# Per-item scatter thresholds for the first three expert row loads, computed from routing counts, and a smaller number of shared-expert halves run ahead

A Trainium2 kernel in raw Bass, reviewed for correctness before it was run.

## The reference

~~~python
import numpy as np
import jax
import jax.numpy as jnp
def _softmax(x, axis=-1):
    return jax.nn.softmax(x, axis=axis)
def _gelu(x):
    return jax.nn.gelu(x, approximate=True)
def _silu(x):
    return jax.nn.silu(x)
def _sigmoid(x):
    return jax.nn.sigmoid(x)
def _layernorm(x, axis=-1, eps=1e-05):
    m = jnp.mean(x, axis=axis, keepdims=True)
    v = jnp.var(x, axis=axis, keepdims=True)
    return (x - m) / jnp.sqrt(v + eps)
def _scatter_add(tgt, idx, src, axis=0):
    return tgt.at[idx].add(src)
def _segment_sum(src, seg, n):
    return jax.ops.segment_sum(src, seg, n)
kernel_name = 'mk_seq_preln_d1_jaxref_r8_9956cf'
def setup_inputs(seed: int=0):
    np.random.seed(seed)
    _w = jnp.asarray
    def _L0_attn_setup():
        import jax, jax.numpy as jnp
        import numpy as np
        NUM_HEADS = 16
        EPS = 1e-06
        def _split_heads(t, h):
            b, s, d = t.shape
            return t.reshape(b, s, h, d // h).transpose(0, 2, 1, 3)
        key = jax.random.key(seed)
        ks = jax.random.split(key, 6)
        b, s, d = (4, 512, 128)
        scale = 1.0 / np.sqrt(d)
        return {'x': jax.random.normal(ks[0], (b, s, d), dtype=jnp.float32), 'wq': jax.random.normal(ks[1], (d, d), dtype=jnp.float32) * scale, 'wk': jax.random.normal(ks[2], (d, d), dtype=jnp.float32) * scale, 'wv': jax.random.normal(ks[3], (d, d), dtype=jnp.float32) * scale, 'wo': jax.random.normal(ks[4], (d, d), dtype=jnp.float32) * scale, 'bo': jnp.zeros((d,), dtype=jnp.float32)}
    _L0_attn_in = _L0_attn_setup()
    def _L0_ffn_setup():
        import jax, jax.numpy as jnp
        import numpy as np
        D_MODEL = 128
        N_EXPERTS = 16
        TOP_K = 2
        EXPERT_DIM = 128
        SHARED_DIM = 256
        B, T = (2, 128)
        key = jax.random.key(seed)
        ks = jax.random.split(key, 7)
        std = 0.02
        return {'x': jax.random.normal(ks[0], (B, T, D_MODEL), dtype=jnp.float32), 'router_w': jax.random.normal(ks[1], (N_EXPERTS, D_MODEL), dtype=jnp.float32) * std, 'gate_up_w': jax.random.normal(ks[2], (N_EXPERTS, D_MODEL, 2 * EXPERT_DIM), dtype=jnp.float32) * std, 'down_w': jax.random.normal(ks[3], (N_EXPERTS, EXPERT_DIM, D_MODEL), dtype=jnp.float32) * std, 'shared_gate_w': jax.random.normal(ks[4], (SHARED_DIM, D_MODEL), dtype=jnp.float32) * std, 'shared_up_w': jax.random.normal(ks[5], (SHARED_DIM, D_MODEL), dtype=jnp.float32) * std, 'shared_down_w': jax.random.normal(ks[6], (D_MODEL, SHARED_DIM), dtype=jnp.float32) * std}
    _L0_ffn_in = _L0_ffn_setup()
    _d = {'L0_attn_x': _L0_attn_in['x'], 'L0_attn_wq': _L0_attn_in['wq'], 'L0_attn_wk': _L0_attn_in['wk'], 'L0_attn_wv': _L0_attn_in['wv'], 'L0_attn_wo': _L0_attn_in['wo'], 'L0_attn_bo': _L0_attn_in['bo'], 'L0_ffn_router_w': _L0_ffn_in['router_w'], 'L0_ffn_gate_up_w': _L0_ffn_in['gate_up_w'], 'L0_ffn_down_w': _L0_ffn_in['down_w'], 'L0_ffn_shared_gate_w': _L0_ffn_in['shared_gate_w'], 'L0_ffn_shared_up_w': _L0_ffn_in['shared_up_w'], 'L0_ffn_shared_down_w': _L0_ffn_in['shared_down_w']}
    _x0 = _d['L0_attn_x']
    _d['L0_attn_x'] = jax.random.normal(jax.random.fold_in(jax.random.key(seed), 1), (16, 256, 128), dtype=_x0.dtype)
    del _x0
    return _d
def reference(L0_attn_x, L0_attn_wq, L0_attn_wk, L0_attn_wv, L0_attn_wo, L0_attn_bo, L0_ffn_router_w, L0_ffn_gate_up_w, L0_ffn_down_w, L0_ffn_shared_gate_w, L0_ffn_shared_up_w, L0_ffn_shared_down_w):
    def _L0_attn_ref(x, wq, wk, wv, wo, bo):
        import jax, jax.numpy as jnp
        import numpy as np
        NUM_HEADS = 16
        EPS = 1e-06
        def _split_heads(t, h):
            b, s, d = t.shape
            return t.reshape(b, s, h, d // h).transpose(0, 2, 1, 3)
        h = NUM_HEADS
        q = _split_heads(x @ wq.T, h)
        k = _split_heads(x @ wk.T, h)
        v = _split_heads(x @ wv.T, h)
        qf = jax.nn.elu(q) + 1.0
        kf = jax.nn.elu(k) + 1.0
        k_sum = jnp.sum(kf, axis=-2)
        denom = jnp.sum(qf * k_sum[:, :, None, :], axis=-1, keepdims=True) + EPS
        kv = jnp.einsum('bhsd,bhse->bhde', kf, v)
        q_kv = jnp.einsum('bhsd,bhde->bhse', qf, kv)
        out = q_kv / denom
        b, _, s, dh = out.shape
        out = out.transpose(0, 2, 1, 3).reshape(b, s, h * dh)
        return out @ wo.T + bo
    def _L0_ffn_ref(x, router_w, gate_up_w, down_w, shared_gate_w, shared_up_w, shared_down_w):
        import jax, jax.numpy as jnp
        import numpy as np
        D_MODEL = 128
        N_EXPERTS = 16
        TOP_K = 2
        EXPERT_DIM = 128
        SHARED_DIM = 256
        B, T = (2, 128)
        Bb, Tt, C = x.shape
        N = Bb * Tt
        E = gate_up_w.shape[0]
        logits = jnp.einsum('btc,ec->bte', x, router_w)
        top_vals, top_idx = jax.lax.top_k(logits, TOP_K)
        gates = jax.nn.sigmoid(top_vals)
        xf = x.reshape(N, C)
        sel = top_idx.reshape(N, TOP_K)
        gw = gates.reshape(N, TOP_K)
        w_full = jnp.zeros((N, E), dtype=x.dtype).at[jnp.arange(N)[:, None], sel].add(gw)
        gu = jnp.einsum('nc,ech->neh', xf, gate_up_w)
        gate, up = jnp.split(gu, 2, axis=-1)
        h = jax.nn.silu(gate) * up
        out_all = jnp.einsum('neh,ehc->nec', h, down_w)
        moe = jnp.einsum('ne,nec->nc', w_full, out_all).reshape(Bb, Tt, C)
        sg = jnp.einsum('btc,sc->bts', x, shared_gate_w)
        su = jnp.einsum('btc,sc->bts', x, shared_up_w)
        shared = jnp.einsum('bts,cs->btc', jax.nn.silu(sg) * su, shared_down_w)
        return moe + shared
    x = L0_attn_x
    x = x + _L0_attn_ref(_layernorm(x, axis=-1), L0_attn_wq, L0_attn_wk, L0_attn_wv, L0_attn_wo, L0_attn_bo)
    x = x + _L0_ffn_ref(_layernorm(x, axis=-1), L0_ffn_router_w, L0_ffn_gate_up_w, L0_ffn_down_w, L0_ffn_shared_gate_w, L0_ffn_shared_up_w, L0_ffn_shared_down_w)
    return x
_drawn_inputs = setup_inputs
def setup_inputs(seed=0):
    import zlib
    import numpy as np
    out = dict(_drawn_inputs(seed))
    spreads = {'L0_attn_bo': (0.0, 0.1)}
    factors = {'L0_attn_wq': 3.425,
     'L0_ffn_router_w': 8.0,
     'L0_ffn_gate_up_w': 8.0,
     'L0_ffn_down_w': 8.0,
     'L0_ffn_shared_gate_w': 6.899,
     'L0_ffn_shared_up_w': 6.837,
     'L0_ffn_shared_down_w': 6.81}
    for name, (base, spread) in spreads.items():
        noise = np.random.default_rng([zlib.crc32(name.encode()), seed]).standard_normal(out[name].shape)
        drawn = base * np.exp(spread * noise) if base else spread * noise
        out[name] = jnp.asarray(drawn.astype(out[name].dtype))
    for name, factor in factors.items():
        out[name] = (out[name] * factor).astype(out[name].dtype)
    return out
~~~

## The kernel before

This version passed the check below.

Parts that the change does not touch are left out, as marked.

~~~python
import concourse.bass as bass
from concourse import mybir
from contextlib import ExitStack
P = 128
D = 128
HEADS = 16
HD = D // HEADS
BATCHES, SEQ = 16, 256
TOKENS = BATCHES * SEQ
EXPERTS, TOP_K = 16, 2
EXP_DIM = 128
SHARED = 256
LN_EPS, ATT_EPS = 1e-5, 1e-6
QUAD = 4
QTOK = QUAD * P
NQ = TOKENS // QTOK
SPQ = QTOK // SEQ
RK = D + HEADS
REGION = TOKENS + P
ROW = D + 2
PAIRS = TOP_K * TOKENS
BLOCKS = PAIRS // P
MAX_ITEMS = BLOCKS + EXPERTS - 1
BODY = 16
TURNS = -(-MAX_ITEMS // BODY)
ITEMS = TURNS * BODY
HALF = 2 * P
HALVES = TOKENS // HALF
AHEAD = 9
WLEAD, YLEAD = 4, 5
SPAN = 144
DONE_FIRST = 16
DUE = {3: (0,), 2: (1,), 1: (2, 3)}
PARTS = 3
PAD_ROWS = 8
YROW = D + 2
T_ROW, T_EXP, T_Y = 0, 1, 2
LAST = [b for b in range(BLOCKS) if b < 4 or b >= BLOCKS - 4 or b % 2 == 1]
C_IDENT, C_TRI, C_MASK = 0, P, 2 * P
C_IOTA = C_MASK + RK
C_BASE = C_IOTA + EXPERTS
C_SLOT = C_BASE + EXPERTS
C_CUM = C_SLOT + 1
C_STRICT = C_CUM + EXPERTS
C_ONE = C_STRICT + EXPERTS
C_BLOCK = C_ONE + EXPERTS
C_ALL = C_BLOCK + BLOCKS
W_Q, W_KV, W_O, W_R = 0, D, 3 * D, 4 * D
W_ALL = 4 * D + EXPERTS
F_EXP = 2 * EXP_DIM + D
F_SG = EXPERTS * F_EXP
F_SU = F_SG + SHARED
F_SD = F_SU + SHARED
F_ALL = F_SD + SHARED // P * D
def preln_block(nc, x, w_att, bo, w_ffn, consts, tokid, out):
    assert BODY % 2 == 0 and P == D == EXP_DIM and BLOCKS % PAD_ROWS == 0
    F32, BF16 = mybir.dt.float32, mybir.dt.bfloat16
    U32, I32 = mybir.dt.uint32, mybir.dt.int32
    ALU, ACT, AX = mybir.AluOpType, mybir.ActivationFunctionType, mybir.AxisListType
    x_v = x.rearrange("(q b p j) c -> q p b (j c)", b=SPQ, p=P, j=2)
    out_v = out.rearrange("(q b p j) c -> q p b (j c)", b=SPQ, p=P, j=2)
    with ExitStack() as ctx:
        def sb(name, shape, dt=F32):
            return ctx.enter_context(nc.sbuf_tensor(name, shape, dt))
        def pb(name, shape):
            return ctx.enter_context(nc.psum_tensor(name, shape, F32))
        def sem(name):
            return ctx.enter_context(nc.semaphore(name))
        routed = nc.dram_tensor("routed", ((EXPERTS + 1) * REGION, ROW), F32, kind="Internal").ap()
        results = nc.dram_tensor("results", (PAIRS, D), F32, kind="Internal").ap()
        res_v = results.rearrange("(q b p j k) c -> q p b (j k c)", b=SPQ, p=P, j=2, k=TOP_K)
        X = sb("X", [P, NQ * QTOK])
        X1 = sb("X1", [P, NQ * QTOK])
        ZT = sb("ZT", [P, NQ * QTOK])
        WA = sb("WA", [P, W_ALL])
        WF = sb("WF", [P, F_ALL])
        CN = sb("CN", [P, C_ALL])
        TOK = sb("TOK", [P, NQ * QUAD * TOP_K], U32)
# ... lines 79 to 90 left out
        ZB = sb("ZB", [P, NQ * QUAD * TOP_K * ROW])
        Z = ZB[:, :].rearrange("p (q t k r) -> p q t k r", q=NQ, t=QUAD, k=TOP_K)
        YL = ZB[:, 0:NQ * TOP_K * QTOK].rearrange("p (q f) -> p q f", q=NQ)
        y_of = ZB[:, 0:NQ * TOP_K * QTOK].rearrange("p (q t k c) -> p q t k c", q=NQ, t=QUAD, k=TOP_K)
        XN = sb("XN", [P, 2, QUAD, D])
        XNT = sb("XNT", [P, 2, QTOK])
# ... lines 97 to 100 left out
        QF = sb("QF", [P, 2, QTOK])
        KF = sb("KF", [P, 2, QUAD, D])
        V = sb("V", [P, 2, QUAD, RK])
        KV = sb("KV", [P, SPQ, RK])
        den = sb("den", [P, QUAD, HEADS])
        rden = sb("rden", [P, QUAD, HEADS])
        att = sb("att", [P, QUAD, D])
        attT = sb("attT", [P, QTOK])
        c_stat = sb("c_stat", [P, QUAD, 6])
        c_mv = sb("c_mv", [P, QUAD, 2])
        c_rs = sb("c_rs", [P, 6, QUAD])
        top = sb("top", [P, QUAD, 8])
        top_i = sb("top_i", [P, QUAD, 8], U32)
        onehot = sb("onehot", [P, QUAD, TOP_K, EXPERTS])
        chosen = sb("chosen", [P, QUAD, EXPERTS], BF16)
        chosen_all = sb("chosen_all", [P, QUAD, EXPERTS], BF16)
        slot = sb("slot", [P, QUAD, EXPERTS])
        slot_k = sb("slot_k", [P, QUAD, TOP_K, EXPERTS])
        ROWS = sb("ROWS", [P, NQ, QUAD, TOP_K], U32)
        gate_e = sb("gate_e", [P, QUAD, TOP_K])
        gate_1 = sb("gate_1", [P, QUAD, TOP_K])
        pad = sb("pad", [P, PAD_ROWS, ROW])
        pad_at = sb("pad_at", [1, EXPERTS], I32)
        cnt_e = sb("cnt_e", [EXPERTS, P])
        ends_a = sb("ends_a", [EXPERTS, 2, P], I32)
        ends_b = sb("ends_b", [EXPERTS, 2, P], I32)
        top_b = sb("top_b", [EXPERTS, P])
        split = sb("split", [EXPERTS, P])
        before = sb("before", [P, EXPERTS])
        before_v = sb("before_v", [P, 2, EXPERTS])
        item = sb("item", [P, 3])
        item_b = sb("item_b", [P, 1])
        item_r = sb("item_r", [P, 2])
        within = sb("within", [P, len(LAST)], BF16)
        table_f = sb("table_f", [P, 3])
        table = sb("table", [1, 3, SPAN], I32)
        done = sb("done", [1, len(LAST)], I32)
        XS = sb("XS", [P, BODY, ROW])
        Y = sb("Y", [P, (BLOCKS + 1) * YROW])
        xhT = attT[:, :].rearrange("p (b a c) -> p b a c", b=2, a=2)
        sg, h = att[:, 0:2, :], att[:, 2:4, :]
        sh_s = [rq[:, :], rk[:, :, :].rearrange("p t c -> p (t c)")]
# ... lines 143 to 170 left out
        s_ones, s_tri, s_bo, s_parts = sem("s_ones"), sem("s_tri"), sem("s_bo"), sem("s_parts")
        a_stats, a_aggr, a_rstd, a_norm = sem("a_stats"), sem("a_aggr"), sem("a_rstd"), sem("a_norm")
        a_ln, a_y, a_n1, a_n2 = sem("a_ln"), sem("a_y"), sem("a_n1"), sem("a_n2")
        a_shift = sem("a_shift")
        c_ln, c_y, c_n1, c_n2 = sem("c_ln"), sem("c_y"), sem("c_n1"), sem("c_n2")
        a_T, a_xT, a_q, a_kv = sem("a_T"), sem("a_xT"), sem("a_q"), sem("a_kv")
        a_rk, a_ek, a_rq, a_eq, a_v = sem("a_rk"), sem("a_ek"), sem("a_rq"), sem("a_eq"), sem("a_v")
        a_kf, a_qf = sem("a_kf"), sem("a_qf")
        b_kv, b_mask, b_num = sem("b_kv"), sem("b_mask"), sem("b_num")
        b_den, b_rden, b_att = sem("b_den"), sem("b_rden"), sem("b_att")
        b_T, b_aT, b_wo = sem("b_T"), sem("b_aT"), sem("b_wo")
        c_x1, c_stats, c_aggr, c_rstd = sem("c_x1"), sem("c_stats"), sem("c_aggr"), sem("c_rstd")
        c_shift, c_za = sem("c_shift"), sem("c_za")
        c_z, c_zdup, c_T, c_zT = sem("c_z"), sem("c_zdup"), sem("c_T"), sem("c_zT")
        c_lg, c_top, c_idx = sem("c_lg"), sem("c_top"), sem("c_idx")
        c_oh, c_ch, c_rank, c_cha = sem("c_oh"), sem("c_ch"), sem("c_rank"), sem("c_cha")
        c_slot, c_slotk, c_rows = sem("c_slot"), sem("c_slotk"), sem("c_rows")
        c_ge, c_g1, c_pay = sem("c_ge"), sem("c_g1"), sem("c_pay")
        scat = [sem("scat0"), sem("scat1"), sem("scat2")]
        t_cnt, t_cnts, t_end, t_int, t_shift, t_split = (sem("t_cnt"), sem("t_cnts"), sem("t_end"), sem("t_int"),
                                                         sem("t_shift"), sem("t_split"))
        t_cum, t_v, t_tab, t_row, t_table = sem("t_cum"), sem("t_v"), sem("t_tab"), sem("t_row"), sem("t_table")
        t_pad, t_still, t_pads, t_zero = sem("t_pad"), sem("t_still"), sem("t_pads"), sem("t_zero")
        xs = [sem(f"xs{j}") for j in range(BODY)]
        ysc = [sem(f"ysc{j}") for j in range(4)]
        s_T, s_xhT, s_gu, s_silu, s_h = sem("s_T"), sem("s_xhT"), sem("s_gu"), sem("s_silu"), sem("s_h")
        s_D, s_y, s_acc = sem("s_D"), sem("s_y"), sem("s_acc")
        h_gu, h_silu, h_h, h_d, h_add = sem("h_gu"), sem("h_silu"), sem("h_h"), sem("h_d"), sem("h_add")
        yl = [sem(f"yl{q}") for q in range(NQ)]
        c_sum, c_out, s_out = sem("c_sum"), sem("c_out"), sem("s_out")
        def wait(eng, semaphore, count):
            if not isinstance(count, int) or count > 0:
                eng.wait_ge(semaphore, count)
        def quad(t, q):
            return t[:, bass.ds(q * QTOK, QTOK)]
        def tiles(q):
            return range(q * QUAD, (q + 1) * QUAD)
        def wait_apart(eng, semaphore, count):
            eng.wait_ge(semaphore, count)
            eng.sem_inc(waited, 1)
        def has(s, lag):
            return 0 <= s - lag < NQ
# ... lines 213 to 218 left out
        def _(sp):
            for q in range(NQ):
                sp.dma_start(quad(X, q).rearrange("p (b f) -> p b f", b=SPQ), x_v[q]).then_inc(s_x[q], 16)
                if q == 2:
                    sp.dma_start(bo_row[:, :], bo.to_broadcast([PARTS, D])).then_inc(s_bo, 16)
            sp.dma_start(WF[:, :], w_ffn).then_inc(s_wf, 16)
            sp.wait_ge(t_pad, 1)
            for g in range(EXPERTS + 1):
                sp.dma_start(routed[g * REGION:g * REGION + P, :].rearrange("(p r) c -> p r c", r=PAD_ROWS),
                             pad[0:P // PAD_ROWS, :, :]).then_inc(t_still, 16)
            sp.dma_start(Y[:, 0:BLOCKS * YROW].rearrange("p (a f) -> p a f", f=PAD_ROWS * ROW),
                         pad[:, :, :].rearrange("p r c -> p (r c)").unsqueeze(1)
                         .to_broadcast([P, BLOCKS // PAD_ROWS, PAD_ROWS * ROW])).then_inc(t_zero, 16)
            sp.dma_start(Y[:, BLOCKS * YROW:], pad[:, 0, :]).then_inc(t_zero, 16)
            sp.wait_ge(t_still, 16 * (EXPERTS + 1))
            sp.wait_ge(t_pad, 2)
            for at in values(sp, pad_at[0:1, :], EXPERTS * REGION):
                sp.dma_start(routed[bass.ds(at, P), :], pad[:, 0, :]).then_inc(t_pads, 16)
            def rows(it):
                return values(sp, table[0:1, T_ROW, bass.ds(it * BODY, BODY)], EXPERTS * REGION)
            def load(it, at, first):
                for j in range(BODY):
                    if j % 2 == 0 and not first:
                        sp.wait_ge(s_acc, it * BODY + (j + 2 - BODY))
                    sp.dma_start(XS[:, j, :], routed[bass.ds(at[j], P), :]).then_inc(xs[j], 16)
            sp.wait_ge(t_table, 2)
            at = rows(0)
            sp.wait_ge(t_pads, 16 * EXPERTS)
            sp.wait_ge(scat[0], 16 * QUAD * TOP_K * NQ // 2)
            sp.wait_ge(scat[1], 16 * QUAD * TOP_K * (NQ // 2 - 1))
            sp.dma_start(XS[:, 0, :], routed[bass.ds(at[0], P), :]).then_inc(xs[0], 16)
            sp.wait_ge(scat[2], 16 * QUAD * TOP_K)
            for j in range(1, BODY):
                sp.dma_start(XS[:, j, :], routed[bass.ds(at[j], P), :]).then_inc(xs[j], 16)
            with sp.Fori(1, TURNS) as it:
                load(it, rows(it), False)
            for s_ in ysc:
                sp.wait_ge(s_, 16 * BLOCKS // 4)
            for q in range(NQ):
                sp.dma_start(YL[:, q, :].rearrange("p (b f) -> p b f", b=SPQ), res_v[q]).then_inc(yl[q], 16)
        @block.gpsimd
        def _(pool):
            for q in range(NQ):
                pool.wait_ge(c_rows, q + 1)
                pool.wait_ge(c_pay, q + 1)
                wait_apart(pool, c_zdup, q + 1)
                for t in range(QUAD):
                    for k in range(TOP_K):
                        nc.gpsimd.indirect_dma_start(
                            routed, bass.IndirectOffsetOnAxis(ap=ROWS[:, q, t, k:k + 1], axis=0),
                            Z[:, q, t, k, :], None).then_inc(scat[2 if q == NQ - 1 else q % 2], 16)
            pool.wait_ge(t_table, 2)
            need = []
            for part in (done[0:1, 0:DONE_FIRST], done[0:1, DONE_FIRST:]):
                need += nc.values_load_multi_w_load_instructions(part, engines=(pool.engine,), min_val=1, max_val=ITEMS)[1]
            for b in range(BLOCKS):
                if b == 0 or b - 1 in LAST:
                    wait_apart(pool, s_acc, need[sum(a < b for a in LAST)])
                nc.gpsimd.indirect_dma_start(
                    results, bass.IndirectOffsetOnAxis(ap=Y[:, b * YROW + D:b * YROW + D + 1].bitcast(U32), axis=0),
                    Y[:, b * YROW:b * YROW + D], None).then_inc(ysc[b % 4], 16)
        @block.scalar
        def _(act):
            act.dma_start(CN[:, :], consts).then_inc(s_cn, 16)
            act.dma_start(WA[:, :], w_att).then_inc(s_wa, 16)
            act.dma_start(TOK[:, :], tokid).then_inc(s_tok, 16)
            def rstd(mv, rs, aggr, ln, y, q, of=range(QUAD)):
                t = slice(of.start, of.stop)
                act.wait_ge(aggr, q + 1)
# ... lines 288 to 309 left out
            def step(s):
# ... lines 311 to 330 left out
                if last:
                    act.wait_ge(c_T, s - 1)
                    nc.scalar.copy(quad(ZT, s - 2), pZ[:, :]).then_inc(c_zT, 1)
                if this:
                    act.wait_ge(a_rq, s + 1)
# ... lines 336 to 345 left out
                if last:
                    act.wait_ge(c_top, s - 1)
                    wait(act, c_g1, s - 2)
                    nc.scalar.activation(gate_e[:, :, :], top[:, :, 0:TOP_K], ACT.Exp, scale=-1.0).then_inc(c_ge, 1)
                    if s == NQ + 1:
                        act.preload_act_table_set("silu_and_others")
# ... lines 352 to 356 left out
            for s in range(-1, NQ + 2):
                step(s)
            def item_t(n, j, rows=True, hid=True):
                a, b = (0 if rows else 1), (2 if hid else 1)
                act.wait_ge(s_T, n + 1)
# ... lines 362 to 369 left out
            for i in range(AHEAD):
                shared(i)
            def body(it, first):
                for j in range(BODY):
                    n = it * BODY + j
# ... lines 375 to 391 left out
        def _(dve):
# ... lines 393 to 397 left out
            nc.vector.memset(V[:, :, :, D:RK], 1.0).then_inc(s_ones, 1)
            def bn_stats(src, at, stat, stats, of=range(QUAD)):
                for t in of:
                    i = nc.vector.bn_stats(stat[:, t, :], src[:, bass.ds(at + t * D, D)])
# ... lines 402 to 407 left out
            def newton1(mv, rs, y, n1, q, of=range(QUAD)):
                t = slice(of.start, of.stop)
                dve.wait_ge(y, q + 1)
                nc.vector.scalar_tensor_tensor(rs[:, 2, t], mv[:, t, 1], LN_EPS, rs[:, 1, t], ALU.add, ALU.mult).then_inc(n1, 1)
            def newton2(rs, n1, n2, q, of=range(QUAD)):
                t = slice(of.start, of.stop)
                dve.wait_ge(n1, q + 1)
                nc.vector.scalar_tensor_tensor(rs[:, 3, t], rs[:, 2, t], -0.5, rs[:, 1, t], ALU.mult, ALU.mult).then_inc(n2, 1)
            def newton3(rs, n2, rstd, q, of=range(QUAD)):
                t = slice(of.start, of.stop)
                dve.wait_ge(n2, q + 1)
                nc.vector.scalar_tensor_tensor(rs[:, 4, t], rs[:, 3, t], 1.5, rs[:, 1, t], ALU.add, ALU.mult).then_inc(rstd, 1)
            def shift1(q):
                t = slice(tiles(q).start, tiles(q).stop)
                dve.wait_ge(a_rstd, q + 1)
                nc.vector.scalar_tensor_tensor(a_rs[:, 5, t], a_mv[:, t, 0], -1.0, a_rs[:, 4, t], ALU.mult, ALU.mult).then_inc(a_shift, 1)
            def residual(q):
                dve.wait_ge(b_wo, q + 1)
                nc.vector.tensor_tensor(quad(X1, q), pO, quad(X, q), ALU.add).then_inc(c_x1, 1)
            def norm2(q):
                dve.wait_ge(c_rstd, q + 1)
                nc.vector.scalar_tensor_tensor(c_rs[:, 5, QUAD // 2:], c_mv[:, QUAD // 2:, 0], -1.0, c_rs[:, 4, QUAD // 2:],
                                               ALU.mult, ALU.mult).then_inc(c_shift, 1)
                for t in range(QUAD // 2):
                    i = nc.vector.tensor_scalar(Z[:, q, t, 0, 0:D], X1[:, bass.ds(q * QTOK + t * D, D)],
                                                c_mv[:, t, 0:1], c_rs[:, 4, t:t + 1], ALU.subtract, ALU.mult)
                i.then_inc(c_z, 1)
            def mask(q):
                dve.wait_ge(b_kv, q + 1)
                wait(dve, b_num, q)
                nc.vector.tensor_tensor(
                    KV[:, :, :], pKV[:, :, 0:RK],
                    CN[:, C_MASK:C_MASK + RK].unsqueeze(1).to_broadcast([P, SPQ, RK]), ALU.mult).then_inc(b_mask, 1)
            def denominators(q):
                dve.wait_ge(b_num, q + 1)
                nc.vector.tensor_scalar(den[:, :, :], pN[:, :, D:RK], ATT_EPS, None, ALU.add).then_inc(b_den, 1)
            def inverses(q):
                dve.wait_ge(b_den, q + 1)
                nc.vector.reciprocal(rden[:, :, :], den[:, :, :]).then_inc(b_rden, 1)
            def attend(q):
                dve.wait_ge(b_rden, q + 1)
                wait(dve, b_T, q)
                nc.vector.tensor_tensor(
                    att[:, :, :].rearrange("p t (h d) -> p t h d", d=HD),
                    pN[:, :, 0:D].rearrange("p t (h d) -> p t h d", d=HD),
                    rden[:, :, :].unsqueeze(3).to_broadcast([P, QUAD, HEADS, HD]), ALU.mult).then_inc(b_att, 1)
            def features_q(q, par):
                dve.wait_ge(a_eq, q + 1)
                wait(dve, b_num, q - 1)
                nc.vector.scalar_tensor_tensor(QF[:, par, :], pQ[:, :], 1.0, eq[:, :], ALU.add, ALU.max).then_inc(a_qf, 1)
            def features_k(q, par):
                dve.wait_ge(a_ek, q + 1)
                wait(dve, b_kv, q - 1)
                nc.vector.scalar_tensor_tensor(KF[:, par, :, :], pKVN[:, :, 0:D], 1.0, ek[:, :, :],
                                               ALU.add, ALU.max).then_inc(a_kf, 1)
            def largest(q):
                wait_apart(dve, c_lg, q + 1)
# ... lines 465 to 479 left out
            def choice(q):
                dve.wait_ge(c_oh, q + 1)
                nc.vector.tensor_tensor(chosen[:, :, :], onehot[:, :, 0, :], onehot[:, :, 1, :], ALU.add).then_inc(c_ch, 1)
            def gates1(q):
                dve.wait_ge(c_ge, q + 1)
                nc.vector.tensor_scalar(gate_1[:, :, :], gate_e[:, :, :], 1.0, None, ALU.add).then_inc(c_g1, 1)
            def gates2(q):
                dve.wait_ge(c_g1, q + 1)
                nc.vector.reciprocal(Z[:, q, :, :, D + 1], gate_1[:, :, :]).then_inc(c_pay, 1)
            def rows1(q):
                dve.wait_ge(c_rank, q + 1)
                nc.vector.tensor_tensor(
                    slot[:, :, :], pR,
                    CN[:, C_BASE:C_BASE + EXPERTS].unsqueeze(1).to_broadcast([P, QUAD, EXPERTS]), ALU.add).then_inc(c_slot, 1)
            def add_choice(q):
                dve.wait_ge(c_ch, q + 1)
                with nc.allow_low_precision("counts up to 8 are exact in bfloat16"):
                    nc.vector.tensor_tensor(chosen_all[:, :, :], chosen_all[:, :, :], chosen[:, :, :], ALU.add).then_inc(c_cha, 1)
            def rows2(q):
                dve.wait_ge(c_slot, q + 1)
                nc.vector.tensor_tensor(slot_k[:, :, :, :], onehot[:, :, :, :],
                                        slot[:, :, :].unsqueeze(2).to_broadcast([P, QUAD, TOP_K, EXPERTS]),
                                        ALU.mult).then_inc(c_slotk, 1)
            def rows3(q):
                dve.wait_ge(c_slotk, q + 1)
                with nc.allow_low_precision("row numbers are whole and below 2 ** 24"):
                    nc.vector.tensor_reduce(ROWS[:, q, :, :], slot_k[:, :, :, :], AX.X, ALU.add).then_inc(c_rows, 1)
            def statistics1(q):
                wait_apart(dve, s_x[q], 16)
# ... lines 509 to 574 left out
            def bias_parts():
                dve.wait_ge(s_bo, 16)
                with nc.allow_low_precision("three bfloat16 parts that add up to the float32 number"):
                    nc.vector.tensor_copy(bo_part[:, 0, :], bo_row[:, :]).then_inc(s_parts, 1)
                    dve.wait_ge(s_parts, 1)
                    nc.vector.tensor_tensor(bo_rest[:, 0, :], bo_row[:, :], bo_part[:, 0, :], ALU.subtract).then_inc(s_parts, 1)
                    dve.wait_ge(s_parts, 2)
                    nc.vector.tensor_copy(bo_part[:, 1, :], bo_rest[:, 0, :]).then_inc(s_parts, 1)
                    dve.wait_ge(s_parts, 3)
                    nc.vector.tensor_tensor(bo_rest[:, 1, :], bo_rest[:, 0, :], bo_part[:, 1, :], ALU.subtract).then_inc(s_parts, 1)
                    dve.wait_ge(s_parts, 4)
                    nc.vector.tensor_copy(bo_part[:, 2, :], bo_rest[:, 1, :]).then_inc(s_parts, 1)
            def bias_rows():
                with nc.allow_low_precision("each row is one of the parts, unchanged"):
                    nc.vector.tensor_scalar(bo_sum[:, 0, :], bo_part[:, 0, :], ident[0:PARTS, 0:1], None, ALU.mult).then_inc(s_parts, 1)
                    for i in range(1, PARTS):
                        dve.wait_ge(s_parts, 5 + i)
                        nc.vector.scalar_tensor_tensor((bo_sum[:, 1, :], bo_parts[:, :])[i - 1], bo_part[:, i, :],
                                                       ident[0:PARTS, i:i + 1], bo_sum[:, i - 1, :],
                                                       ALU.mult, ALU.add).then_inc(s_parts, 1)
            statistics1(0)
            statistics2(0)
            dve.wait_ge(s_cn, 16)
            nc.vector.tensor_copy(tri[:, :], CN[:, C_TRI:C_TRI + P]).then_inc(s_tri, 1)
            newton(0)
            statistics1(1)
# ... lines 601 to 610 left out
            def hidden(n, j):
                dve.wait_ge(s_silu, n + 1)
                nc.vector.tensor_tensor(h[:, j % 2, :], pGU[j % 2][:, EXP_DIM:2 * EXP_DIM], sg[:, j % 2, :],
                                        ALU.mult).then_inc(s_h, 1)
            def gather(n, j, y):
                dve.wait_ge(s_D, n + 1)
                wait(dve, s_y, n)
                part = Y[:, bass.ds(y, D)]
                nc.vector.scalar_tensor_tensor(part, pY[j % 2], XS[:, j, D + 1:D + 2], part, ALU.mult, ALU.add).then_inc(s_y, 1)
            def gather_row(n, j, y):
                wait(dve, s_acc, n)
                index = Y[:, D:].bitcast(U32)[:, bass.ds(y, 1)]
                nc.vector.tensor_tensor(index, XS[:, j, D:D + 1], index, ALU.add).then_inc(s_acc, 1)
            def shared_h(i):
                dve.wait_ge(h_silu, i + 1)
                wait(dve, h_d, i - 1)
                nc.vector.tensor_tensor(sh_h[i % 2], banks_of(i)[1], sh_s[i % 2], ALU.mult).then_inc(h_h, 1)
            def shared_add(i):
                dve.wait_ge(h_d, i + 1)
                x1 = X1[:, bass.ds(i * HALF, HALF)]
                nc.vector.tensor_tensor(x1, down_bank(i), x1, ALU.add).then_inc(h_add, 1)
            dve.wait_ge(t_cnt, 1)
            nc.vector.tensor_tensor(pad_at[0:1, :], pZ[0:1, 256:256 + EXPERTS], CN[0:1, C_BASE:C_BASE + EXPERTS],
                                    ALU.add).then_inc(t_pad, 1)
            nc.vector.tensor_copy(cnt_e[:, :], pZ[0:EXPERTS, 0:P]).then_inc(t_cnts, 1)
            shared_h(0)
            dve.wait_ge(t_end, 1)
            end = pZ[0:EXPERTS, P:2 * P]
            nc.vector.tensor_scalar(ends_a[:, 0, :], end, float(P - 1), None, ALU.add)
            nc.vector.tensor_copy(ends_a[:, 1, :], end).then_inc(t_int, 1)
            dve.wait_ge(t_int, 1)
            nc.vector.tensor_single_scalar(ends_b[:, :, :], ends_a[:, :, :], 7, ALU.arith_shift_right).then_inc(t_shift, 1)
            dve.wait_ge(t_shift, 1)
            nc.vector.tensor_copy(top_b[:, :], ends_b[:, 0, :])
            nc.vector.tensor_tensor(split[:, :], ends_b[:, 0, :], ends_b[:, 1, :], ALU.subtract).then_inc(t_split, 1)
            shared_h(1)
            shared_add(0)
            dve.wait_ge(t_cum, 1)
            slot_id = CN[:, C_SLOT:C_SLOT + 1]
            nc.vector.tensor_scalar(before[:, :], pZ[:, 0:EXPERTS], slot_id, None, ALU.is_le).then_inc(t_v, 1)
            dve.wait_ge(t_v, 1)
            nc.vector.tensor_tensor(before_v[:, :, :], before[:, :].unsqueeze(1).to_broadcast([P, 2, EXPERTS]),
                                    pZ[:, EXPERTS:3 * EXPERTS].rearrange("p (a e) -> p a e", a=2), ALU.mult).then_inc(t_v, 1)
            nc.vector.tensor_reduce(item[:, 0:1], before[:, :], AX.X, ALU.add).then_inc(t_v, 1)
            dve.wait_ge(t_v, 3)
            nc.vector.tensor_reduce(item[:, 1:3], before_v[:, :, :], AX.X, ALU.add).then_inc(t_v, 1)
            nc.vector.tensor_scalar(table_f[:, T_EXP:T_EXP + 1], item[:, 0:1], float(EXPERTS - 1), float(F_EXP), ALU.min, ALU.mult)
            dve.wait_ge(t_v, 4)
            nc.vector.tensor_scalar(item_b[:, :], item[:, 1:2], -1.0, slot_id, ALU.mult, ALU.add).then_inc(t_v, 1)
            nc.vector.tensor_scalar(item_r[:, 0:1], item[:, 0:1], float(REGION), item[:, 2:3], ALU.mult, ALU.subtract).then_inc(t_v, 1)
            dve.wait_ge(t_v, 6)
            nc.vector.scalar_tensor_tensor(item_r[:, 1:2], item_b[:, :], float(P), item_r[:, 0:1], ALU.mult, ALU.add).then_inc(t_v, 1)
            nc.vector.tensor_scalar(table_f[:, T_Y:T_Y + 1], item_b[:, :], float(BLOCKS), float(YROW), ALU.min, ALU.mult)
            nc.vector.tensor_scalar(within[:, :], CN[:, C_BLOCK:C_BLOCK + len(LAST)], item_b[:, :], None, ALU.is_ge)
            dve.wait_ge(t_v, 7)
            nc.vector.tensor_scalar(table_f[:, T_ROW:T_ROW + 1], item_r[:, 1:2], float(P), float(EXPERTS * REGION),
                                    ALU.add, ALU.min).then_inc(t_tab, 1)
            shared_h(2)
            shared_add(1)
# ... lines 670 to 681 left out
            dve.wait_ge(t_zero, 32)
            def body(it, first):
                y = values(dve, table[0:1, T_Y, bass.ds(it * BODY, BODY)], BLOCKS * YROW)
                for j in range(BODY):
# ... lines 686 to 701 left out
            def total(q):
                dve.wait_ge(yl[q], 16)
                dve.wait_ge(h_add, 2 * q + 2)
                x1 = quad(X1, q).rearrange("p (t c) -> p t c", t=QUAD)
                nc.vector.tensor_tensor(x1, x1, y_of[:, q, :, 0, :], ALU.add).then_inc(c_sum, 1)
                dve.wait_ge(c_sum, q + 1)
                nc.vector.tensor_tensor(x1, x1, y_of[:, q, :, 1, :], ALU.add).then_inc(c_out, 1)
            for i in range(AHEAD, HALVES):
                shared_h(i)
# ... lines 711 to 720 left out
        def _(pe):
# ... lines 722 to 772 left out
            def queries(q):
                wait(pe, a_qf, q)
                nc.tensor.matmul(pQ[:, :], WA[:, W_Q:W_Q + D], XNT[:, q % 2, :], start=True, stop=True).then_inc(a_q, 1)
            def numerators(q):
                pe.wait_ge(a_qf, q + 1)
# ... lines 778 to 877 left out
            for s in range(NQ + 3):
                step(s)
            def transposes(n, it, j, rows=True, hid=True):
                if rows:
                    pe.wait_ge(xs[j], it * 16 + 16)
                if rows:
                    i = nc.tensor.transpose(pXH[j % 2][:, 0, :], XS[:, j, 0:D], ident)
# ... lines 885 to 888 left out
            def gate_up(n, j, w):
                pe.wait_ge(s_xhT, n + 1)
                nc.tensor.matmul(pGU[j % 2][:, 0:2 * EXP_DIM], xhT[:, j % 2, 0, :],
                                 WF[:, bass.ds(w, 2 * EXP_DIM)], start=True, stop=True).then_inc(s_gu, 1)
            def down(n, j, w, paired=True):
                if not paired:
                    pe.wait_ge(s_xhT, n + 4)
                wait(pe, s_y, n - 1)
                nc.tensor.matmul(pY[j % 2], xhT[:, (j + 3) % 2, 1, :], WF[:, 2 * EXP_DIM:][:, bass.ds(w, D)],
                                 start=True, stop=True).then_inc(s_D, 1)
            def experts(it, count):
                return values(pe, table[0:1, T_EXP, bass.ds(it * BODY, count)], (EXPERTS - 1) * F_EXP)
            def body(it, first):
                w = experts(it, BODY + WLEAD)
                for j in range(BODY):
                    n = it * BODY + j
                    transposes(n, it, j, hid=not (first and j < 3))
                    if not (first and j < 1):
                        gate_up(n - 1, (j - 1) % BODY, w[j + 3])
                    if first and j == 4:
                        pe.wait_ge(h_add, AHEAD)
                    if not (first and j < 4):
                        down(n - 4, (j - 4) % BODY, w[j])
            hold(pAT, 4)
            pe.wait_ge(c_cha, NQ)
            pe.wait_ge(c_slot, NQ)
            for t in range(QUAD):
                nc.tensor.matmul(pZ[0:EXPERTS, 0:P], chosen_all[:, t, :], ones[:, :], start=(t == 0), stop=(t == QUAD - 1))
            for t in range(QUAD):
                i = nc.tensor.matmul(pZ[0:1, 256:256 + EXPERTS], ones[:, 0:1], chosen_all[:, t, :],
                                     start=(t == 0), stop=(t == QUAD - 1))
            i.then_inc(t_cnt, 1)
            hold(pAT, 2)
            pe.wait_ge(t_cnts, 1)
            nc.tensor.matmul(pZ[0:EXPERTS, P:2 * P], CN[0:EXPERTS, C_CUM:C_CUM + EXPERTS], cnt_e[:, :],
                             start=True, stop=True).then_inc(t_end, 1)
            hold(pAT, 3)
            shared_d(0)
            shared_gu(3)
            pe.wait_ge(t_split, 1)
            pe.wait_ge(t_pad, 2)
            nc.tensor.matmul(pZ[:, 0:2 * EXPERTS], split[:, :], CN[0:EXPERTS, C_STRICT:C_STRICT + 2 * EXPERTS],
                             start=True, stop=False)
            nc.tensor.matmul(pZ[:, 0:EXPERTS], top_b[:, :], CN[0:EXPERTS, C_ONE:C_ONE + EXPERTS], start=False, stop=True)
            nc.tensor.matmul(pZ[:, 2 * EXPERTS:3 * EXPERTS], cnt_e[:, :], CN[0:EXPERTS, C_ONE:C_ONE + EXPERTS],
                             start=True, stop=True).then_inc(t_cum, 1)
            shared_d(1)
            shared_gu(4)
            pe.wait_ge(t_tab, 1)
            for a in (T_ROW, T_EXP, T_Y):
                nc.tensor.matmul(pZ[0:1, (a + 1) * P:(a + 2) * P], table_f[:, a:a + 1], ident, start=True, stop=True)
            nc.tensor.matmul(pZ[0:1, 64:64 + len(LAST)], ones[:, 0:1], within[:, :], start=True, stop=True).then_inc(t_row, 1)
            for i in range(2, AHEAD):
                shared_d(i, max(0, i - (AHEAD - 4)))
# ... lines 943 to 962 left out
def kernel(L0_attn_x, L0_attn_wq, L0_attn_wk, L0_attn_wv, L0_attn_wo, L0_attn_bo, L0_ffn_router_w,
# ... lines 964 to 969 left out
    w_att = np.ascontiguousarray(np.concatenate(
        [t(L0_attn_wq), t(L0_attn_wk), t(L0_attn_wv), t(L0_attn_wo), t(L0_ffn_router_w)], axis=1))
    experts = np.concatenate([np.asarray(L0_ffn_gate_up_w), np.asarray(L0_ffn_down_w)], axis=2)
    experts = experts.transpose(1, 0, 2).reshape(P, -1)
    s_down = t(L0_ffn_shared_down_w).reshape(SHARED // P, P, D).transpose(1, 0, 2).reshape(P, -1)
    w_ffn = np.ascontiguousarray(np.concatenate(
        [experts, t(L0_ffn_shared_gate_w), t(L0_ffn_shared_up_w), s_down], axis=1))
    i, c = np.arange(P)[:, None], np.arange(P)[None, :]
    e = np.arange(EXPERTS)[None, :]
    consts = np.zeros((P, C_ALL), f32)
    consts[:, C_IDENT:C_IDENT + P] = i == c
    consts[:, C_TRI:C_TRI + P] = i < c
    consts[:, C_MASK:C_MASK + D] = i // HD == c // HD
    consts[:, C_MASK + D:C_MASK + RK] = i // HD == e
    consts[:, C_IOTA:C_IOTA + EXPERTS] = e
    consts[:, C_BASE:C_BASE + EXPERTS] = P + e * REGION
    consts[:, C_SLOT:C_SLOT + 1] = i
    consts[0:EXPERTS, C_CUM:C_CUM + EXPERTS] = i[:EXPERTS] <= e
    consts[0:EXPERTS, C_STRICT:C_STRICT + EXPERTS] = i[:EXPERTS] < e
    consts[0:EXPERTS, C_ONE:C_ONE + EXPERTS] = i[:EXPERTS] == e
    consts[:, C_BLOCK:C_BLOCK + len(LAST)] = np.array(LAST, f32)[None, :]
    q, b, j, k = np.meshgrid(np.arange(NQ), np.arange(SPQ), np.arange(2), np.arange(TOP_K), indexing="ij")
    tokid = ((q * QTOK + b * SEQ + j) * TOP_K + k).reshape(1, -1) + 2 * TOP_K * i
    arrays = {
        "x": np.ascontiguousarray(np.asarray(L0_attn_x).reshape(TOKENS, D)),
        "w_att": w_att,
        "bo": np.ascontiguousarray(np.asarray(L0_attn_bo).reshape(1, D)),
        "w_ffn": w_ffn,
        "consts": consts,
        "tokid": tokid.astype(np.uint32),
    }
    nc = bacc.Bacc("TRN2", target_bir_lowering=False, num_devices=1)
    args = [nc.dram_tensor(n, a.shape, mybir.dt.from_np(a.dtype), kind="ExternalInput").ap() for n, a in arrays.items()]
    out = nc.dram_tensor("out", (TOKENS, D), mybir.dt.float32, kind="ExternalOutput").ap()
    preln_block(nc, *args, out)
    r = run_bass_kernel_spmd(nc, [arrays], core_ids=[0])
    return r.results[0]["out"].reshape(BATCHES, SEQ, D)
~~~

## The change

The first expert items belong to expert 0, and most of their rows are scattered before the last quad of tokens. The kernel counts expert 0's rows from the earlier quads and compares that count with the end of each of the first `FIRST` items. From this it derives a per-item threshold on the last quad's scatter semaphore. An item that lies wholly in earlier rows can then be loaded while the last scatters still run, and any other item waits for all of them. `AHEAD` drops from 9 to 8 so that the expert loop can start sooner.

~~~diff
--- before.py
+++ after.py
@@ -25,11 +25,12 @@
 TURNS = -(-MAX_ITEMS // BODY)
 ITEMS = TURNS * BODY
 HALF = 2 * P
 HALVES = TOKENS // HALF
-AHEAD = 9
+AHEAD = 8
 WLEAD, YLEAD = 4, 5
 SPAN = 144
+FIRST = 3
 DONE_FIRST = 16
 DUE = {3: (0,), 2: (1,), 1: (2, 3)}
 PARTS = 3
 PAD_ROWS = 8
@@ -43,9 +44,10 @@
 C_CUM = C_SLOT + 1
 C_STRICT = C_CUM + EXPERTS
 C_ONE = C_STRICT + EXPERTS
 C_BLOCK = C_ONE + EXPERTS
-C_ALL = C_BLOCK + BLOCKS
+C_FIRST = C_BLOCK + BLOCKS
+C_ALL = C_FIRST + FIRST
 W_Q, W_KV, W_O, W_R = 0, D, 3 * D, 4 * D
 W_ALL = 4 * D + EXPERTS
 F_EXP = 2 * EXP_DIM + D
 F_SG = EXPERTS * F_EXP
@@ -120,8 +122,12 @@
         gate_e = sb("gate_e", [P, QUAD, TOP_K])
         gate_1 = sb("gate_1", [P, QUAD, TOP_K])
         pad = sb("pad", [P, PAD_ROWS, ROW])
         pad_at = sb("pad_at", [1, EXPERTS], I32)
+        first_all = sb("first_all", [1, EXPERTS + 1])
+        first_count = sb("first_count", [1, 1])
+        first_late = sb("first_late", [1, FIRST])
+        first_need = sb("first_need", [1, FIRST], I32)
         cnt_e = sb("cnt_e", [EXPERTS, P])
         ends_a = sb("ends_a", [EXPERTS, 2, P], I32)
         ends_b = sb("ends_b", [EXPERTS, 2, P], I32)
         top_b = sb("top_b", [EXPERTS, P])
@@ -185,13 +191,14 @@
         c_lg, c_top, c_idx = sem("c_lg"), sem("c_top"), sem("c_idx")
         c_oh, c_ch, c_rank, c_cha = sem("c_oh"), sem("c_ch"), sem("c_rank"), sem("c_cha")
         c_slot, c_slotk, c_rows = sem("c_slot"), sem("c_slotk"), sem("c_rows")
         c_ge, c_g1, c_pay = sem("c_ge"), sem("c_g1"), sem("c_pay")
-        scat = [sem("scat0"), sem("scat1"), sem("scat2")]
+        scat, scat_last = [sem("scat0"), sem("scat1")], sem("scat_last")
         t_cnt, t_cnts, t_end, t_int, t_shift, t_split = (sem("t_cnt"), sem("t_cnts"), sem("t_end"), sem("t_int"),
                                                          sem("t_shift"), sem("t_split"))
         t_cum, t_v, t_tab, t_row, t_table = sem("t_cum"), sem("t_v"), sem("t_tab"), sem("t_row"), sem("t_table")
         t_pad, t_still, t_pads, t_zero = sem("t_pad"), sem("t_still"), sem("t_pads"), sem("t_zero")
+        t_first = sem("t_first")
         xs = [sem(f"xs{j}") for j in range(BODY)]
         ysc = [sem(f"ysc{j}") for j in range(4)]
         s_T, s_xhT, s_gu, s_silu, s_h = sem("s_T"), sem("s_xhT"), sem("s_gu"), sem("s_silu"), sem("s_h")
         s_D, s_y, s_acc = sem("s_D"), sem("s_y"), sem("s_acc")
@@ -235,24 +242,29 @@
             for at in values(sp, pad_at[0:1, :], EXPERTS * REGION):
                 sp.dma_start(routed[bass.ds(at, P), :], pad[:, 0, :]).then_inc(t_pads, 16)
             def rows(it):
                 return values(sp, table[0:1, T_ROW, bass.ds(it * BODY, BODY)], EXPERTS * REGION)
-            def load(it, at, first):
+            def load(it, at):
                 for j in range(BODY):
-                    if j % 2 == 0 and not first:
+                    if j % 2 == 0:
                         sp.wait_ge(s_acc, it * BODY + (j + 2 - BODY))
                     sp.dma_start(XS[:, j, :], routed[bass.ds(at[j], P), :]).then_inc(xs[j], 16)
             sp.wait_ge(t_table, 2)
             at = rows(0)
+            sp.wait_ge(t_first, 4)
+            need = nc.values_load_multi_w_load_instructions(first_need[0:1, :], engines=(sp.engine,), min_val=1,
+                                                            max_val=16 * QUAD * TOP_K)[1]
             sp.wait_ge(t_pads, 16 * EXPERTS)
             sp.wait_ge(scat[0], 16 * QUAD * TOP_K * NQ // 2)
             sp.wait_ge(scat[1], 16 * QUAD * TOP_K * (NQ // 2 - 1))
-            sp.dma_start(XS[:, 0, :], routed[bass.ds(at[0], P), :]).then_inc(xs[0], 16)
-            sp.wait_ge(scat[2], 16 * QUAD * TOP_K)
-            for j in range(1, BODY):
+            for j in range(FIRST):
+                sp.wait_ge(scat_last, need[j])
+                sp.dma_start(XS[:, j, :], routed[bass.ds(at[j], P), :]).then_inc(xs[j], 16)
+            sp.wait_ge(scat_last, 16 * QUAD * TOP_K)
+            for j in range(FIRST, BODY):
                 sp.dma_start(XS[:, j, :], routed[bass.ds(at[j], P), :]).then_inc(xs[j], 16)
             with sp.Fori(1, TURNS) as it:
-                load(it, rows(it), False)
+                load(it, rows(it))
             for s_ in ysc:
                 sp.wait_ge(s_, 16 * BLOCKS // 4)
             for q in range(NQ):
                 sp.dma_start(YL[:, q, :].rearrange("p (b f) -> p b f", b=SPQ), res_v[q]).then_inc(yl[q], 16)
@@ -265,9 +277,9 @@
                 for t in range(QUAD):
                     for k in range(TOP_K):
                         nc.gpsimd.indirect_dma_start(
                             routed, bass.IndirectOffsetOnAxis(ap=ROWS[:, q, t, k:k + 1], axis=0),
-                            Z[:, q, t, k, :], None).then_inc(scat[2 if q == NQ - 1 else q % 2], 16)
+                            Z[:, q, t, k, :], None).then_inc(scat[q % 2] if q < NQ - 1 else scat_last, 16)
             pool.wait_ge(t_table, 2)
             need = []
             for part in (done[0:1, 0:DONE_FIRST], done[0:1, DONE_FIRST:]):
                 need += nc.values_load_multi_w_load_instructions(part, engines=(pool.engine,), min_val=1, max_val=ITEMS)[1]
@@ -631,9 +643,18 @@
                 nc.vector.tensor_tensor(x1, down_bank(i), x1, ALU.add).then_inc(h_add, 1)
             dve.wait_ge(t_cnt, 1)
             nc.vector.tensor_tensor(pad_at[0:1, :], pZ[0:1, 256:256 + EXPERTS], CN[0:1, C_BASE:C_BASE + EXPERTS],
                                     ALU.add).then_inc(t_pad, 1)
+            nc.vector.tensor_copy(first_all[:, :], pZ[0:1, 256:273]).then_inc(t_first, 1)
             nc.vector.tensor_copy(cnt_e[:, :], pZ[0:EXPERTS, 0:P]).then_inc(t_cnts, 1)
+            dve.wait_ge(t_first, 1)
+            nc.vector.tensor_tensor(first_count[:, :], first_all[:, 0:1], first_all[:, EXPERTS:], ALU.subtract).then_inc(t_first, 1)
+            dve.wait_ge(t_first, 2)
+            nc.vector.tensor_scalar(first_late[:, :], CN[0:1, C_FIRST:C_FIRST + FIRST], first_count[:, :], None,
+                                    ALU.is_gt).then_inc(t_first, 1)
+            dve.wait_ge(t_first, 3)
+            nc.vector.tensor_scalar(first_need[:, :], first_late[:, :], float(16 * QUAD * TOP_K - 1), 1.0,
+                                    ALU.mult, ALU.add).then_inc(t_first, 1)
             shared_h(0)
             dve.wait_ge(t_end, 1)
             end = pZ[0:EXPERTS, P:2 * P]
             nc.vector.tensor_scalar(ends_a[:, 0, :], end, float(P - 1), None, ALU.add)
@@ -916,8 +937,11 @@
                 nc.tensor.matmul(pZ[0:EXPERTS, 0:P], chosen_all[:, t, :], ones[:, :], start=(t == 0), stop=(t == QUAD - 1))
             for t in range(QUAD):
                 i = nc.tensor.matmul(pZ[0:1, 256:256 + EXPERTS], ones[:, 0:1], chosen_all[:, t, :],
                                      start=(t == 0), stop=(t == QUAD - 1))
+            for t in range(QUAD):
+                i = nc.tensor.matmul(pZ[0:1, 272:272 + EXPERTS], ones[:, 0:1], chosen[:, t, :],
+                                     start=(t == 0), stop=(t == QUAD - 1))
             i.then_inc(t_cnt, 1)
             hold(pAT, 2)
             pe.wait_ge(t_cnts, 1)
             nc.tensor.matmul(pZ[0:EXPERTS, P:2 * P], CN[0:EXPERTS, C_CUM:C_CUM + EXPERTS], cnt_e[:, :],
@@ -987,8 +1011,9 @@
     consts[0:EXPERTS, C_CUM:C_CUM + EXPERTS] = i[:EXPERTS] <= e
     consts[0:EXPERTS, C_STRICT:C_STRICT + EXPERTS] = i[:EXPERTS] < e
     consts[0:EXPERTS, C_ONE:C_ONE + EXPERTS] = i[:EXPERTS] == e
     consts[:, C_BLOCK:C_BLOCK + len(LAST)] = np.array(LAST, f32)[None, :]
+    consts[:, C_FIRST:C_FIRST + FIRST] = P * (np.arange(FIRST, dtype=f32) + 1)[None, :]
     q, b, j, k = np.meshgrid(np.arange(NQ), np.arange(SPQ), np.arange(2), np.arange(TOP_K), indexing="ij")
     tokid = ((q * QTOK + b * SEQ + j) * TOP_K + k).reshape(1, -1) + 2 * TOP_K * i
     arrays = {
         "x": np.ascontiguousarray(np.asarray(L0_attn_x).reshape(TOKENS, D)),
~~~

## The check

The check is the build for the chip, then a run in the instruction-level simulator with its race detector on. The run must end, and the outputs must be finite and agree with the reference within bounds. The ways it can end:

A. it passes
B. a data race: two accesses to the same memory (SBUF, PSUM or DRAM) that nothing orders, a PSUM bank conflict among them
C. a semaphore race: a wait that different increments can meet, or an increment or clear that is not ordered with a wait and can change what the wait sees
D. deadlock or hang: instructions wait on each other for ever, whether the build finds the cycle, the simulator stops, or the run times out
E. NaN or inf turns up in an output or on the way
F. wrong values: finite, but they differ from the reference by more than the check allows
G. a read of memory that was never written or still holds another tile's data, or an access out of bounds
H. the build refuses the kernel: no space, an operand or instruction that the hardware rules do not allow, or a check of the builder such as low-precision accumulation
I. the chip stops the program with an error

## The review, before the run

**Count in PSUM.** The new group writes `pZ[0:1, 272:272 + EXPERTS]` from `chosen`. `pe.wait_ge(c_cha, NQ)` puts it after `add_choice(NQ-1)`, which itself waited on `choice(NQ-1)`, so `chosen` holds the last quad. No later quad rewrites it. Its `start` clears the accumulate bits of the bank in that quadrant, but both earlier groups are closed and their data stays. `t_cnt` moved to the last matmul of the new group. Safe.

**Reuse of pZ.** `first_all` reads columns 256..272, all of them written. The next PE write to the bank waits on `t_cnts`, which comes later in DVE order, just as for the `pad_at` read that already passed. Columns 256..383 are overwritten by the `T_EXP` row after `t_tab`. DVE has by then waited on `t_first >= 1`, so that read has finished. Safe.

**The t_first chain.** There are four increments (copy, subtract, compare, scale), each waited on before the next step. SP waits for 4 before it loads registers. No stale scalar is read.

**Arithmetic.** `first_count` is expert 0's total minus its share of the last quad. `first_late` is `128*(j+1) > count`. `first_need` is 127+1 = 128 or 0+1 = 1. Full completion is 16 × 4 × 2 = 128. The values are exact in fp32 and are stored as int32, as `pad_at` is.

**Rows read early.** Expert 0 starts at pair 0, so item j is rows P+128j onward of region 0. Ranks rise with the quad, so a non-late item touches only rows from quads 0..6. Those are covered by `scat[0] >= 512` (quads 0, 2, 4, 6) and `scat[1] >= 384` (quads 1, 3, 5). If expert 0 has fewer rows, the item is late and waits for 128. Pads start at P+count, past those rows, and are waited on by `t_pads`. The old version already loaded item 0 beside the last scatters and passed, so these accesses are compared by real address.

**AHEAD = 8.** The visible uses are parametric: `range(AHEAD)`, `range(2, AHEAD)`, `i - (AHEAD - 4)`, `wait_ge(h_add, AHEAD)` and `range(AHEAD, HALVES)`. The hard-coded `shared_gu(3)` and `shared_gu(4)` still fit. The bank rotation is in omitted lines, so a small doubt stays.

**Space.** The additions are about 100 bytes per partition, one more semaphore and three SP registers. `C_ALL`, `consts` and `CN` grow together.

**Least trusted: `sp.wait_ge(scat_last, need[j])` with need 1.** Pool issues eight indirect DMAs for the last quad, each doing `then_inc(..., 16)` on `scat_last`, with no wait between them. The Trainium skill's DMA page says that DMAs from one queue are not ordered in completion and that an intermediate semaphore value does not tell which data landed. So a wait for 1 can be met by whichever of the eight finishes first.

The old version loaded item 0 with no such wait. The earlier item 0 load therefore implies that expert 0 had at least 128 early rows, so `need[0]` is almost surely 1 at run time.

Every other visible wait on a DMA semaphore asks for the full sum (`t_still`, `t_pads`, `scat`, `ysc`, `t_zero`). Otherwise there is one semaphore per transfer in flight (`xs[j]`, `yl[q]`, `s_x[q]`). This is the only partial threshold on a semaphore shared by unordered transfers.

The loaded bytes do not depend on which DMA meets the wait, so values and addresses stay right. A detector that asks whether the increment meeting a wait is unique would still report it. It passes only if the detector treats the Pool queue's completions as ordered or ignores waits that guard no data.

**Deadlock.** `scat_last` reaches 128 without anything from SP's loads, and `t_first` reaches 4 before `t_table`. None seen.

Chances: A 35, B 4, C 52, D 3, E 0.5, F 2, G 1, H 2, I 0.5.

Forecast: C.

## The result

The version failed with a semaphore race.

~~~text
SemaphoreRace: SP (I-5009) waits for semaphore $175 scat_last >= 1, which can be met by Pool (I-711) (incremented it to 16) and also by Pool (I-732) (incremented it to 128): on hardware the wait may pass after either.
~~~

## The repair

A later version passed the same check. Against the failing version:

~~~diff
--- before.py
+++ after.py
@@ -187,18 +187,19 @@
         b_T, b_aT, b_wo = sem("b_T"), sem("b_aT"), sem("b_wo")
         c_x1, c_stats, c_aggr, c_rstd = sem("c_x1"), sem("c_stats"), sem("c_aggr"), sem("c_rstd")
         c_shift, c_za = sem("c_shift"), sem("c_za")
         c_z, c_zdup, c_T, c_zT = sem("c_z"), sem("c_zdup"), sem("c_T"), sem("c_zT")
         c_lg, c_top, c_idx = sem("c_lg"), sem("c_top"), sem("c_idx")
         c_oh, c_ch, c_rank, c_cha = sem("c_oh"), sem("c_ch"), sem("c_rank"), sem("c_cha")
         c_slot, c_slotk, c_rows = sem("c_slot"), sem("c_slotk"), sem("c_rows")
         c_ge, c_g1, c_pay = sem("c_ge"), sem("c_g1"), sem("c_pay")
         scat, scat_last = [sem("scat0"), sem("scat1")], sem("scat_last")
+        rows_in = sem("rows_in")
         t_cnt, t_cnts, t_end, t_int, t_shift, t_split = (sem("t_cnt"), sem("t_cnts"), sem("t_end"), sem("t_int"),
                                                          sem("t_shift"), sem("t_split"))
         t_cum, t_v, t_tab, t_row, t_table = sem("t_cum"), sem("t_v"), sem("t_tab"), sem("t_row"), sem("t_table")
         t_pad, t_still, t_pads, t_zero = sem("t_pad"), sem("t_still"), sem("t_pads"), sem("t_zero")
         t_first = sem("t_first")
         xs = [sem(f"xs{j}") for j in range(BODY)]
         ysc = [sem(f"ysc{j}") for j in range(4)]
         s_T, s_xhT, s_gu, s_silu, s_h = sem("s_T"), sem("s_xhT"), sem("s_gu"), sem("s_silu"), sem("s_h")
         s_D, s_y, s_acc = sem("s_D"), sem("s_y"), sem("s_acc")
@@ -246,49 +247,54 @@
             def load(it, at):
                 for j in range(BODY):
                     if j % 2 == 0:
                         sp.wait_ge(s_acc, it * BODY + (j + 2 - BODY))
                     sp.dma_start(XS[:, j, :], routed[bass.ds(at[j], P), :]).then_inc(xs[j], 16)
             sp.wait_ge(t_table, 2)
             at = rows(0)
             sp.wait_ge(t_first, 4)
             need = nc.values_load_multi_w_load_instructions(first_need[0:1, :], engines=(sp.engine,), min_val=1,
-                                                            max_val=16 * QUAD * TOP_K)[1]
+                                                            max_val=2)[1]
             sp.wait_ge(t_pads, 16 * EXPERTS)
-            sp.wait_ge(scat[0], 16 * QUAD * TOP_K * NQ // 2)
-            sp.wait_ge(scat[1], 16 * QUAD * TOP_K * (NQ // 2 - 1))
             for j in range(FIRST):
-                sp.wait_ge(scat_last, need[j])
+                sp.wait_ge(rows_in, need[j])
                 sp.dma_start(XS[:, j, :], routed[bass.ds(at[j], P), :]).then_inc(xs[j], 16)
+            sp.wait_ge(rows_in, 1)
             sp.wait_ge(scat_last, 16 * QUAD * TOP_K)
             for j in range(FIRST, BODY):
                 sp.dma_start(XS[:, j, :], routed[bass.ds(at[j], P), :]).then_inc(xs[j], 16)
             with sp.Fori(1, TURNS) as it:
                 load(it, rows(it))
             for s_ in ysc:
                 sp.wait_ge(s_, 16 * BLOCKS // 4)
             for q in range(NQ):
                 sp.dma_start(YL[:, q, :].rearrange("p (b f) -> p b f", b=SPQ), res_v[q]).then_inc(yl[q], 16)
         @block.gpsimd
         def _(pool):
             for q in range(NQ):
                 pool.wait_ge(c_rows, q + 1)
                 pool.wait_ge(c_pay, q + 1)
                 wait_apart(pool, c_zdup, q + 1)
                 for t in range(QUAD):
+                    if q == NQ - 1 and t == 2:
+                        pool.wait_ge(scat[0], 16 * QUAD * TOP_K * NQ // 2)
+                        pool.wait_ge(scat[1], 16 * QUAD * TOP_K * (NQ // 2 - 1))
+                        pool.sem_inc(rows_in, 1)
                     for k in range(TOP_K):
                         nc.gpsimd.indirect_dma_start(
                             routed, bass.IndirectOffsetOnAxis(ap=ROWS[:, q, t, k:k + 1], axis=0),
                             Z[:, q, t, k, :], None).then_inc(scat[q % 2] if q < NQ - 1 else scat_last, 16)
             pool.wait_ge(t_table, 2)
             need = []
             for part in (done[0:1, 0:DONE_FIRST], done[0:1, DONE_FIRST:]):
                 need += nc.values_load_multi_w_load_instructions(part, engines=(pool.engine,), min_val=1, max_val=ITEMS)[1]
+            wait_apart(pool, scat_last, 16 * QUAD * TOP_K)
+            pool.sem_inc(rows_in, 1)
             for b in range(BLOCKS):
                 if b == 0 or b - 1 in LAST:
                     wait_apart(pool, s_acc, need[sum(a < b for a in LAST)])
                 nc.gpsimd.indirect_dma_start(
                     results, bass.IndirectOffsetOnAxis(ap=Y[:, b * YROW + D:b * YROW + D + 1].bitcast(U32), axis=0),
                     Y[:, b * YROW:b * YROW + D], None).then_inc(ysc[b % 4], 16)
         @block.scalar
         def _(act):
             act.dma_start(CN[:, :], consts).then_inc(s_cn, 16)
@@ -646,20 +652,20 @@
                                     ALU.add).then_inc(t_pad, 1)
             nc.vector.tensor_copy(first_all[:, :], pZ[0:1, 256:273]).then_inc(t_first, 1)
             nc.vector.tensor_copy(cnt_e[:, :], pZ[0:EXPERTS, 0:P]).then_inc(t_cnts, 1)
             dve.wait_ge(t_first, 1)
             nc.vector.tensor_tensor(first_count[:, :], first_all[:, 0:1], first_all[:, EXPERTS:], ALU.subtract).then_inc(t_first, 1)
             dve.wait_ge(t_first, 2)
             nc.vector.tensor_scalar(first_late[:, :], CN[0:1, C_FIRST:C_FIRST + FIRST], first_count[:, :], None,
                                     ALU.is_gt).then_inc(t_first, 1)
             dve.wait_ge(t_first, 3)
-            nc.vector.tensor_scalar(first_need[:, :], first_late[:, :], float(16 * QUAD * TOP_K - 1), 1.0,
-                                    ALU.mult, ALU.add).then_inc(t_first, 1)
+            nc.vector.tensor_scalar(first_need[:, :], first_late[:, :], 1.0, None,
+                                    ALU.add).then_inc(t_first, 1)
             shared_h(0)
             dve.wait_ge(t_end, 1)
             end = pZ[0:EXPERTS, P:2 * P]
             nc.vector.tensor_scalar(ends_a[:, 0, :], end, float(P - 1), None, ALU.add)
             nc.vector.tensor_copy(ends_a[:, 1, :], end).then_inc(t_int, 1)
             dve.wait_ge(t_int, 1)
             nc.vector.tensor_single_scalar(ends_b[:, :, :], ends_a[:, :, :], 7, ALU.arith_shift_right).then_inc(t_shift, 1)
             dve.wait_ge(t_shift, 1)
             nc.vector.tensor_copy(top_b[:, :], ends_b[:, 0, :])
~~~

## Which parts matter

Each of these was run through the same check:

- only the part of the repair at lines 196 to 196 (from `t_cnt, t_cnts, t_end, t_int, t_shift, t_split = (sem("t_cnt"), sem("t_`) of the failing version: failed with a semaphore race, as before
- only the part of the repair at lines 655 to 656 (from `nc.vector.tensor_scalar(first_need[:, :], first_late[:, :], float(16 *`) of the failing version: failed with a semaphore race, as before
- the repair without its part at lines 255 to 262 (from `max_val=16 * QUAD * TOP_K)[1]`) of the failing version: failed with a semaphore race, as before
- the repair without its part at lines 278 to 278 (from `for k in range(TOP_K):`) of the failing version: deadlocked ("DeadlockException: Deadlock detected! / simulate(): machine quiescent with 21 timeline(s) still parked — deadlock: /   core 0 I-1063: parked on SemWait { wait: SyncWait { sync_type: semaphore, id: 220, ant_name: Some("s_acc"), wait_mode: sem_ge_reg, wait_value: None, wait_reg: Some("Pool_tmp_load_done_733") }, receive_overhead_ns: 8 }")
- the repair without its part at lines 286 to 286 (from `for b in range(BLOCKS):`) of the failing version: deadlocked ("DeadlockException: Deadlock detected! / simulate(): machine quiescent with 21 timeline(s) still parked — deadlock: /   core 0 I-1063: parked on SemWait { wait: SyncWait { sync_type: semaphore, id: 220, ant_name: Some("s_acc"), wait_mode: sem_ge_reg, wait_value: None, wait_reg: Some("Pool_tmp_load_done_736") }, receive_overhead_ns: 8 }")

## Why

The fault is one wait in SP's stream:

`sp.wait_ge(scat_last, need[j])`

`need[j]` comes from `first_need`, which is `late * 127 + 1`, so it is 1 or 128. For the last quad, Pool issues `QUAD * TOP_K` = 8 indirect DMAs. Each does `.then_inc(..., 16)` on `scat_last`, with no wait between them.

A wait for 128 needs all eight increments, so it has one meaning. A wait for 1 is met by whichever of the eight arrives first. Nothing orders their completions.

The message states exactly this. In the simulated order, I-711 took the semaphore to 16, the first of eight, and I-732 took it to 128, the last. Either could have met `>= 1`.

The value 1 was meant as "no need to wait for the last quad". The rows of such an item were already covered by the full waits `scat[0] >= 512` and `scat[1] >= 384`. The wait for 1 therefore protects no data, but it is still a partial threshold on a semaphore shared by unordered transfers.

The repair gives SP a counter with ordered steps. `rows_in` is raised only by Pool, with `pool.sem_inc(rows_in, 1)`, twice in program order:

- The first increment follows Pool's full waits on `scat[0]` and `scat[1]`. Value 1 means that quads 0 to 6 have landed.
- The second follows `wait_apart(pool, scat_last, 16 * QUAD * TOP_K)`. Value 2 means that the last quad has landed too.

`first_need` becomes `late + 1`, which is 1 or 2, and SP waits on `rows_in`. Each value is reached by one particular increment. This cures the ambiguity and does not merely hide it: no partial sum of the increments on `scat_last` is waited on any more.

The runs of parts agree:

- The declaration alone, or the new `first_need` arithmetic alone, leaves the race. SP still waits on `scat_last` for a small number.
- The repair without SP's part also races, for the same reason.
- Without the first increment, or without the second, the program deadlocks. In Pool's code order both increments precede the `s_acc` waits, and Pool is parked on `s_acc`, so the one remaining increment has happened and `rows_in` stands at 1. SP's waits on `need[j]` stand before the loads that the expert loop needs. If one of them asks for 2, that load never starts, `s_acc` stays short, and Pool parks. SP's own parked line is not printed, so this step is inferred.

Two facts about the data follow. The message shows that some `need[j]` was 1, and the deadlocks, by the inference above, imply that some item was late. Since `128*(j+1) > count` can only turn true as j grows, item 0 was early and item 2 was late. Item 1 is not settled.

`AHEAD = 8`, the extra matmul group at column 272, the `C_FIRST` constants and the count, subtract and compare steps are not at fault. They stand unchanged in the version that passes.

The evidence does not settle some points. The repair without its arithmetic part was not run; by the code, `first_need` of a late item would then be 128, a value that `rows_in` never reaches. Whether `sp.wait_ge(rows_in, 1)` after the loop is needed was not run alone; every `need[j]` is already at least 1. Nor was it run whether placing the first increment at `t == 2` matters for anything but time.

## On a chip

By the code, this wait would probably do no harm on a chip: an item with need 1 reads only rows from quads 0 to 6, and SP has already waited for those in full on `scat[0]` and `scat[1]`. This rests on row ranks rising with the quad, whose matmuls are partly left out, and no chip run is shown. The same threshold would be a real fault if data depended on it, since the Trainium skill's page "DMA: Bandwidth & Descriptors" says that an intermediate semaphore value does not tell which bytes have landed.

## The review in hindsight

The review named the right line and the right letter. The deciding step was to count eight DMAs of 16 on one semaphore against a threshold of 1: "So a wait for 1 can be met by whichever of the eight finishes first." It then checked that the value 1 would really occur, from the fact that the old version loaded item 0 beside the last scatters. The message, which shows a wait for `>= 1`, bears this out.

It also kept two questions apart: whether the loaded bytes are right, and whether the wait has a single meaning. Comparing with the other visible waits on DMA semaphores, all full sums or one semaphore per transfer, made the odd one visible.

One point was stated more firmly than the printed code allows: that ranks rise with the quad rests in part on lines that are left out. It did not affect the forecast.

## What to carry to other kernels

When a wait's threshold is computed at run time, list every value it can take and ask for each one which increment meets it. With several unordered DMAs in flight on one semaphore, only the full sum says that all of them have landed; here a threshold of 1 was reported as a race although, by the code, it guards no data. To express "earlier batch landed" and "everything landed" as two values, let one engine wait for each full sum and then raise a separate counter in its own program order. Each step of such a counter must then really occur, since removing either increment here ended in a deadlock.
